# A change to a kernel

A Trainium2 kernel in Tile. Each change is traced through the code before it is run; then its result is given, and at the end why.

## The reference

~~~python
import numpy as np
import jax
import jax.numpy as jnp
def _softmax(x, axis=-1):
    return jax.nn.softmax(x, axis=axis)
def _gelu(x):
    return jax.nn.gelu(x, approximate=True)
def _silu(x):
    return jax.nn.silu(x)
def _sigmoid(x):
    return jax.nn.sigmoid(x)
def _layernorm(x, axis=-1, eps=1e-5):
    m = jnp.mean(x, axis=axis, keepdims=True)
    v = jnp.var(x, axis=axis, keepdims=True)
    return (x - m) / jnp.sqrt(v + eps)
def _scatter_add(tgt, idx, src, axis=0):
    return tgt.at[idx].add(src)
def _segment_sum(src, seg, n):
    return jax.ops.segment_sum(src, seg, n)
kernel_name = 'mk_adj_resnorm_d1_adj_512_30ed13'
def setup_inputs(seed: int = 0):
    np.random.seed(seed)
    _w = jnp.asarray
    def _rec_inputs():
        import jax
        import jax.numpy as jnp
        _gk = jax.random.key(seed)
        x = -0.0002928 + 1 * jax.random.normal(jax.random.fold_in(_gk, 1), (4096, 512), jnp.float32)
        _w = (1.0 + jnp.arange(4096, dtype=jnp.float32)) ** -0.5
        _w = _w / _w.mean()
        _pij = jnp.clip(0.00390625 * _w[:, None] * _w[None, :], 0.0, 1.0)
        _a = jax.random.uniform(jax.random.fold_in(_gk, 2), (4096, 4096)) < _pij
        _a = jnp.logical_or(_a, jnp.eye(4096, dtype=bool))
        _af = _a.astype(jnp.float32)
        _af = _af * jax.random.uniform(jax.random.fold_in(_gk, 3), (4096, 4096), jnp.float32, 0.05, 1e+09)
        adj = _af
        return x, adj
    x, adj = _rec_inputs()
    def _L0_gnn_setup():
        import jax, jax.numpy as jnp
        import numpy as np
        N_HEADS = 4
        N_HIDDEN = 512
        SLOPE = 0.01
        NEG = -1000000000.0
        key = jax.random.key(seed)
        k1, k2, k3, k4 = jax.random.split(key, 4)
        N, F_IN = (8192, 512)
        h = jax.random.normal(k1, (N, F_IN), dtype=jnp.float32)
        W = jax.random.normal(k2, (F_IN, N_HIDDEN * N_HEADS), dtype=jnp.float32) * 0.05
        a = jax.random.normal(k3, (N_HEADS, 2 * N_HIDDEN, 1), dtype=jnp.float32) * 0.05
        adj_mat = jnp.where(jax.random.uniform(k4, (N, N)) < 0.01, 0.0, NEG).astype(jnp.float32)
        return {'h': h, 'adj_mat': adj_mat, 'W': W, 'a': a}
    _L0_gnn_all = _L0_gnn_setup()
    _L0_gnn_in = {k: v for k, v in _L0_gnn_all.items() if k in ('W', 'a', )}
    del _L0_gnn_all
    return {
        "x": x,
        "adj": adj,
        "L0_gnn_W": _L0_gnn_in["W"],
        "L0_gnn_a": _L0_gnn_in["a"],
    }
def reference(x, adj, L0_gnn_W, L0_gnn_a):
    import jax
    import jax.numpy as jnp
    def _L0_gnn_ref(h, adj_mat, W, a):
        import jax, jax.numpy as jnp
        import numpy as np
        N_HEADS = 4
        N_HIDDEN = 512
        SLOPE = 0.01
        NEG = -1000000000.0
        N = h.shape[0]
        ht = (h @ W).reshape(N, N_HEADS, N_HIDDEN).transpose(1, 0, 2)
        a_src = a[:, :N_HIDDEN, 0]
        a_dst = a[:, N_HIDDEN:, 0]
        src = jnp.einsum('hnd,hd->hn', ht, a_src)
        dst = jnp.einsum('hnd,hd->hn', ht, a_dst)
        e = jax.nn.leaky_relu(src[:, :, None] + dst[:, None, :], SLOPE) + adj_mat[None]
        att = jax.nn.softmax(e, axis=-1)
        h_prime = jnp.einsum('hij,hjd->hid', att, ht)
        return h_prime.mean(axis=0)
    x = _layernorm(x + _L0_gnn_ref(x, adj, L0_gnn_W, L0_gnn_a), axis=-1)
    return x
~~~

## The kernel

This version passes the check below.

~~~python
from contextlib import ExitStack
import concourse.bass as bass
import concourse.tile as tile
from concourse import mybir
from concourse.bass import ds, ts
from concourse.masks import make_identity
from concourse._compat import with_exitstack
F32 = mybir.dt.float32
U32 = mybir.dt.uint32
I32 = mybir.dt.int32
AF = mybir.ActivationFunctionType
OP = mybir.AluOpType
AX = mybir.AxisListType
SLOPE = 0.01
EPS = 1e-5
LOWEST = -3.4028234663852886e38
HINTED = tuple(getattr(mybir.EngineType, name) for name in ("PE", "Activation", "DVE", "Pool"))
P = 128
C = 512
E = 32
E_EARLY = 16
E_LAST = 64
EARLY = 18
LAST = 4
@with_exitstack
def gat_resnorm_kernel(
    ctx: ExitStack,
    tc: tile.TileContext,
    x: bass.AP,
    adj: bass.AP,
    W: bass.AP,
    a: bass.AP,
    out: bass.AP,
):
    nc = tc.nc
    N, D = x.shape
    H = a.shape[0]
    KB = D // P
    NB = N // P
    ctx.enter_context(tc.manual_schedule())
    keep = ctx.enter_context(tc.tile_pool(name="keep", bufs=1))
    ident = keep.tile([P, P], F32, name="ident")
    v = keep.tile([P, KB, 2 * H], F32, name="v")
    n_bad = keep.tile([1, NB], I32, name="n_bad")
    any_bad = keep.tile([1, 1], I32, name="any_bad")
    leading_rows(tc, x, adj, W, a, out, ident, v, n_bad, any_bad)
    flag = nc.values_load(any_bad[0:1, 0:1], min_val=0, max_val=N)
    with tc.If(flag > 0, preferred_fallthrough_block=True, label="general"):
        general(tc, x, adj, W, out, ident, v, n_bad)
@with_exitstack
def leading_rows(ctx, tc, x, adj, W, a, out, ident, v, n_bad, any_bad):
    nc = tc.nc
    N, D = x.shape
    H = a.shape[0]
    KB, NB = D // P, N // P
    AHEAD = 5
    Q = 4
    PIECES = 4
    LATE = NB - Q
    BEHIND = LATE - Q
    once = ctx.enter_context(tc.tile_pool(name="once", bufs=1))
    adj_pool = ctx.enter_context(tc.tile_pool(name="adj_pool", bufs=AHEAD + 1))
    y_pool = ctx.enter_context(tc.tile_pool(name="y_pool", bufs=4))
    lead_pool = ctx.enter_context(tc.tile_pool(name="lead_pool", bufs=1))
    LEADS = (8, 8, LAST)
    small = ctx.enter_context(tc.tile_pool(name="small", bufs=5))
    rows = ctx.enter_context(tc.tile_pool(name="rows", bufs=2))
    psum = ctx.enter_context(tc.tile_pool(name="psum", bufs=4, space=bass.MemoryType.PSUM))
    adj_rows = adj.rearrange("(p nb) m -> nb p m", nb=NB)
    spans = ((E_EARLY, 0, EARLY), (E, EARLY, NB - LAST), (E_LAST, NB - LAST, NB))
    adj_segs = {e: adj.rearrange("n (s e) -> (n s) e", e=e) for e, _, _ in spans}
    x_rows = x.rearrange("(p nb) d -> p nb d", nb=NB)
    out_rows = out.rearrange("(p nb) d -> p nb d", nb=NB)
    w_blocks = W.rearrange("(p kb) (h d) -> p (kb h) d", p=P, h=H)
    once.tile([P, 24], F32, name="pad")
    hold = once.tile([P, NB, D], F32, name="hold")
    w_at = NB - KB * H
    w_sum = once.tile([P, KB, D], F32, name="w_sum")
    a_rows = once.tile([2 * H, D], F32, name="a_rows")
    once.tile([P, 32], F32, name="pad_end")
    adj_t = {}
    def pieces(ib):
        return PIECES if ib == NB - 1 else 2 if ib >= LATE else 1
    def load_adj(ib):
        if 0 <= ib < NB:
            t = adj_t[ib] = adj_pool.tile([P, N], F32, name="adj_t")
            n = pieces(ib)
            for k in range(n):
                nc.sync.dma_start(t[:, ts(k, N // n)], adj_rows[ib][:, ts(k, N // n)])
    def load_x(lo, n):
        nc.sync.dma_start(hold[:, ds(lo, n), :], x_rows[:, ds(lo, n), :])
    def load_w(kb, n):
        nc.sync.dma_start(hold[:, ds(w_at + kb * H, n * H), :], w_blocks[:, ds(kb * H, n * H), :])
    load_adj(0)
    for s in range(2):
        for h in range(0, H, H // 2):
            nc.scalar.dma_start(
                a_rows[ds(s * H + h, H // 2), :], a[ds(h, H // 2), ts(s, D), :].rearrange("h d o -> h (d o)")
            )
    for kb in range(0, KB, 2):
        load_w(kb, 2)
        load_adj(kb // 2 + 1)
    for ib in range(KB // 2 + 1, AHEAD):
        load_adj(ib)
    load_x(0, Q)
    make_identity(nc, ident)
    first = once.tile([P, NB], U32, name="first")
    for e, lo, hi in spans:
        nc.gpsimd.iota(
            first[:, lo:hi], pattern=[[N // e, hi - lo]], base=lo * N // e, channel_multiplier=NB * N // e
        )
    ones = once.tile([P, P], F32, name="ones")
    nc.gpsimd.memset(ones, 1.0)
    width = once.tile([P, len(spans)], U32, name="width")
    for k, (e, _, _) in enumerate(spans):
        nc.gpsimd.iota(width[:, k : k + 1], pattern=[[0, 1]], base=e, channel_multiplier=0)
    power = once.tile([P, 3], F32, name="power")
    nc.gpsimd.memset(power, -0.5)
    eps = once.tile([P, 1], F32, name="eps")
    nc.gpsimd.memset(eps, EPS)
    top = once.tile([P, NB, 8], F32, name="top")
    inner = once.tile([P, NB, 8], F32, name="inner")
    xx = once.tile([P, NB], F32, name="xx")
    nm = once.tile([P, NB], F32, name="nm")
    sd = once.tile([P, NB], F32, name="sd")
    lead_by = once.tile([P, 1], F32, name="lead_by")
    def span_of(ib):
        return next(k for k, (_, lo, hi) in enumerate(spans) if lo <= ib < hi)
    seg_of, at_of, lead_of, y_t, yt_of, o_ps = {}, {}, {}, {}, {}, {}
    def segment_maxima(ib, lo, hi):
        e = spans[span_of(ib)][0]
        if lo == 0:
            seg_of[ib] = small.tile([P, N // e], F32, name=f"seg{e}", bufs=2)
        n = max(pieces(ib), 2)
        for k in range(lo * n // PIECES, hi * n // PIECES):
            nc.vector.tensor_reduce(
                seg_of[ib][:, ts(k, N // e // n)],
                adj_t[ib][:, ts(k, N // n)].rearrange("p (s e) -> p s e", e=e), axis=AX.X, op=OP.max,
            )
    def find_segment(ib):
        seg = seg_of.pop(ib)
        nc.vector.max(out=top[:, ib, :], in_=seg)
        at = at_of[ib] = small.tile([P, 8], U32, name="at")
        nc.vector.max_index(at, top[:, ib, :], seg)
        if ib < NB - 1:
            fetch_segment(ib)
    def fetch_segment(ib):
        at = at_of.pop(ib)
        row = small.tile([P, 1], U32, name="row")
        nc.gpsimd.tensor_tensor(row, at[:, 0:1], first[:, ib : ib + 1], op=OP.add)
        k = span_of(ib)
        e = spans[k][0]
        lead = lead_pool.tile([P, e], F32, name=f"lead{e}", bufs=LEADS[k])
        nc.gpsimd.indirect_dma_start(
            out=lead, out_offset=None, in_=adj_segs[e],
            in_offset=bass.IndirectOffsetOnAxis(ap=row[:, :1], axis=0),
        )
        lead_of[ib] = lead
        if ib < NB - 1:
            start = at_of[ib] = small.tile([P, 1], U32, name="start")
            nc.gpsimd.tensor_tensor(start, at[:, 0:1], width[:, k : k + 1], op=OP.mult)
    def gather_rows(ib, col):
        y = y_t[ib] = y_pool.tile([P, D], F32, name="y")
        nc.gpsimd.indirect_dma_start(
            out=y, out_offset=None, in_=x,
            in_offset=bass.IndirectOffsetOnAxis(ap=col[:, :1], axis=0),
        )
    def find_inner(ib):
        nc.vector.max(out=inner[:, ib, :], in_=lead_of[ib])
    def find_column(ib):
        if ib < BEHIND:
            find_inner(ib)
        within = small.tile([P, 8], U32, name="within")
        nc.vector.max_index(within, top[:, ib, :], lead_of[ib])
        col = small.tile([P, 1], U32, name="col")
        nc.gpsimd.tensor_tensor(col, at_of.pop(ib), within[:, 0:1], op=OP.add)
        gather_rows(ib, col)
    def find_column_in_row(ib):
        col = small.tile([P, 8], U32, name="col")
        nc.vector.max_index(col, top[:, ib, :], adj_t[ib])
        gather_rows(ib, col)
    def turn(ib):
        y = y_t.pop(ib)
        tp = psum.tile([P, KB, P], F32, name="tp", bufs=2)
        for kb in range(KB):
            nc.tensor.transpose(tp[:, kb, :], y[:, ds(kb, P, KB)], ident)
        yt = yt_of[ib] = rows.tile([P, KB, P], F32, name="yt")
        nc.scalar.copy(yt, tp)
    def residual(ib):
        start = ib not in o_ps
        if start:
            o_ps[ib] = psum.tile([P, D], F32, name="o")
        nc.tensor.matmul(o_ps[ib], ident, hold[:, ib, :], start=start, stop=False)
    def products(ib, lo=0, hi=KB):
        start = ib not in o_ps
        if start:
            o_ps[ib] = psum.tile([P, D], F32, name="o")
        for kb in range(lo, hi):
            nc.tensor.matmul(
                o_ps[ib], yt_of[ib][:, kb, :], w_sum[:, kb, :],
                start=(start and kb == 0), stop=(kb == KB - 1),
            )
    def row_norm(ib):
        sq = rows.tile([P, D], F32, name="sq")
        nc.scalar.activation(sq, hold[:, ib, :], AF.Square, accum_out=xx[:, ib : ib + 1])
    def put_by(ib):
        if ib == BEHIND:
            o_ps["by"] = adj_pool.tile([P, N // D, D], F32, name="adj_t")
        nc.scalar.copy(o_ps["by"][:, ib - BEHIND, :], o_ps.pop(ib))
    def add_x(engine, ib):
        o = o_ps[ib] = o_ps["by"][:, ib - BEHIND, :]
        engine.tensor_add(o, o, hold[:, ib, :])
    def stats(ib):
        o, i = o_ps[ib], slice(ib, ib + 1)
        sq = rows.tile([P, D], F32, name="sq")
        nc.scalar.activation(sq, o, AF.Identity, scale=-1.0 / D, accum_out=nm[:, i])
        sq = rows.tile([P, D], F32, name="sq")
        nc.scalar.activation(sq, o, AF.Square, bias=nm[:, i], accum_out=sd[:, i])
    def rstd(i):
        nc.gpsimd.tensor_scalar(sd[:, i], sd[:, i], 1.0 / D, EPS, op0=OP.mult, op1=OP.add)
        nc.gpsimd.tensor_tensor(sd[:, i], sd[:, i], power[:, : i.stop - i.start], op=OP.pow)
        nc.gpsimd.tensor_mul(nm[:, i], nm[:, i], sd[:, i])
    def finish(ib):
        i = slice(ib, ib + 1)
        nc.scalar.activation(hold[:, ib, :], o_ps.pop(ib), AF.Identity, bias=nm[:, i], scale=sd[:, i])
    def residual_in_halves(ib):
        o_ps[ib] = [psum.tile([P, D // 2], F32, name="o") for _ in range(2)]
        for k, o in enumerate(o_ps[ib]):
            nc.tensor.matmul(o, ident, hold[:, ib, ts(k, D // 2)], start=True, stop=False)
    def products_of_half(ib, k):
        for kb in range(KB):
            nc.tensor.matmul(
                o_ps[ib][k], yt_of[ib][:, kb, :], w_sum[:, kb, ts(k, D // 2)],
                start=False, stop=(kb == KB - 1),
            )
    mean_var, rt = {}, {}
    def moments(ib):
        if ib < NB - 1:
            st = small.tile([P, nc.vector.BN_STATS_DIM], F32, name="st", bufs=2)
            nc.vector.bn_stats(st, o_ps[ib])
        else:
            st = halves_st
        mv = mean_var[ib] = small.tile([P, nc.vector.BN_AGGR_DIM], F32, name="mv", bufs=3)
        nc.vector.bn_aggr(mv, st)
        r = rt[ib] = sd[:, ib : ib + 1]
        nc.scalar.activation(r, mv[:, 1:2], AF.Sqrt, bias=eps)
    def factor(ib, shift=False):
        nc.vector.reciprocal(rt[ib], rt[ib])
        if shift:
            nc.vector.scalar_tensor_tensor(
                nm[:, ib : ib + 1], mean_var[ib][:, 0:1], -1.0, rt[ib], op0=OP.mult, op1=OP.mult
            )
    def normalise(ib, o, columns=slice(0, D)):
        nc.vector.tensor_scalar(
            hold[:, ib, columns], o, mean_var[ib][:, 0:1], rt[ib], op0=OP.subtract, op1=OP.mult
        )
    halves_st = once.tile([P, 2, nc.vector.BN_STATS_DIM], F32, name="halves_st")
    def stats_of_half(ib, k):
        nc.vector.bn_stats(halves_st[:, k, :], o_ps[ib][k])
    def finish_in_halves(ib):
        halves, i = o_ps.pop(ib), slice(ib, ib + 1)
        normalise(ib, halves[0], slice(0, D // 2))
        nc.scalar.activation(hold[:, ib, D // 2 :], halves[1], AF.Identity, bias=nm[:, i], scale=sd[:, i])
    def store(queue, lo, n):
        queue.dma_start(out_rows[:, ds(lo, n), :], hold[:, ds(lo, n), :])
    def mean_of_heads(kb):
        o = psum.tile([P, D], F32, name="o")
        for h in range(H):
            nc.tensor.matmul(o, ident, hold[:, w_at + kb * H + h, :], start=(h == 0), stop=(h == H - 1))
        nc.scalar.activation(w_sum[:, kb, :], o, AF.Copy, scale=1.0 / H)
    at_d = once.tile([P, KB, 2 * H], F32, name="at_d")
    vn = once.tile([P, 1], F32, name="vn")
    pv = psum.tile([P, KB, 2 * H], F32, name="pv", bufs=1)
    def turn_a():
        tp = psum.tile([P, KB, P], F32, name="tp", bufs=2)
        for k in range(KB):
            nc.tensor.transpose(tp[:, k, : 2 * H], a_rows[:, ts(k, P)], ident[: 2 * H, : 2 * H])
        nc.scalar.copy(at_d, tp[:, :, : 2 * H])
    def turn_w(kb, h):
        tp = psum.tile([P, KB, P], F32, name="tp", bufs=2)
        for k in range(KB):
            nc.tensor.transpose(tp[:, k, :], hold[:, w_at + kb * H + h, ts(k, P)], ident)
        wt = rows.tile([P, KB, P], F32, name="wt")
        nc.scalar.copy(wt, tp)
        return wt
    def head_vector(kb, h, wt):
        for k in range(KB):
            nc.tensor.matmul(
                pv[:, kb, h : 2 * H : H], wt[:, k, :], at_d[:, k, h : 2 * H : H],
                start=(k == 0), stop=(k == KB - 1),
            )
    def head_norms():
        nc.vector.tensor_copy(v, pv)
        vv = once.tile([P, KB, 2 * H], F32, name="vv")
        nc.vector.tensor_mul(vv, v, v)
        pn = psum.tile([P, KB, 2 * H], F32, name="px", bufs=1)
        nc.tensor.matmul(pn, ones, vv, start=True, stop=True)
        n2 = once.tile([P, 2 * H], F32, name="n2")
        nc.vector.tensor_reduce(n2, pn.rearrange("p k c -> p c k"), axis=AX.X, op=OP.add)
        nc.scalar.activation(n2, n2, AF.Sqrt)
        both = once.tile([P, H], F32, name="both")
        nc.vector.tensor_add(both, n2[:, :H], n2[:, H:])
        nc.vector.tensor_reduce(vn, both, axis=AX.X, op=OP.max)
    xg = once.tile([1, 1], F32, name="xg")
    of_bound = {}
    def bound(part):
        if part == 0:
            xm = once.tile([P, 1], F32, name="xm")
            nc.vector.tensor_reduce(xm, xx, axis=AX.X, op=OP.max)
            px = of_bound[0] = psum.tile([1, P], F32, name="px", bufs=1)
            nc.tensor.transpose(px, xm, ident)
        elif part == 1:
            nc.vector.tensor_reduce(xg, of_bound[0], axis=AX.X, op=OP.max)
        elif part == 2:
            pb = of_bound[2] = psum.tile([P, 1], F32, name="px", bufs=1)
            nc.tensor.matmul(pb, ones[0:1, :], xg, start=True, stop=True)
        else:
            nc.vector.tensor_mul(lead_by, of_bound[2], vn)
            nc.vector.tensor_scalar(lead_by, lead_by, 1.05, 110.0, op0=OP.mult, op1=OP.add)
    gap = once.tile([P, NB], F32, name="gap")
    def test():
        a1 = top[:, :, 0]
        nc.vector.tensor_tensor(gap, top[:, :, 1], inner[:, :, 1], op=OP.max)
        size = once.tile([P, NB], F32, name="size")
        nc.vector.scalar_tensor_tensor(size, a1, -1.0, a1, op0=OP.mult, op1=OP.max)
        nc.vector.tensor_sub(gap, a1, gap)
        nc.vector.tensor_scalar(size, size, -(2.0 ** -22), lead_by, op0=OP.mult, op1=OP.subtract)
        nc.vector.scalar_tensor_tensor(gap, gap, 0.9999, size, op0=OP.mult, op1=OP.add)
        nc.vector.tensor_scalar(gap, gap, 0.0, None, op0=OP.is_gt)
    def count():
        pg = psum.tile([1, NB], F32, name="px", bufs=1)
        nc.tensor.matmul(pg, ones[:, 0:1], gap, start=True, stop=True)
        return pg
    def report(pg):
        nc.vector.tensor_scalar(n_bad, pg, -1.0, float(P), op0=OP.mult, op1=OP.add)
        total = once.tile([1, 1], F32, name="total")
        nc.vector.tensor_reduce(total, pg, axis=AX.X, op=OP.add)
        nc.vector.tensor_scalar(any_bad, total, -1.0, float(N), op0=OP.mult, op1=OP.add)
    x_at = {Q - 1: (Q, 2 * Q), 3 * Q - 1: (3 * Q, Q), 4 * Q - 1: (4 * Q, 2 * Q)}
    vectors = [(kb, h) for kb in range(KB) for h in range(H)]
    vectors_at = {t: 2 if t < 3 else 1 for t in range(1, 15)}
    COLUMN, PROJECT, STATS, FINISH = 2, 3, 4, 6
    for t in range(NB):
        if t == NB // 2:
            tc.mark_branch_hint_location("general", engines=HINTED)
        if t in x_at:
            load_x(*x_at[t])
        if t + AHEAD == NB - 1:
            load_x(LATE, Q)
        load_adj(t + AHEAD)
        middle = 1 if t == NB - 1 else 2
        segment_maxima(t, 0, middle)
        if t >= COLUMN:
            find_column(t - COLUMN)
        segment_maxima(t, middle, PIECES)
        pair = FINISH <= t < BEHIND + FINISH and t % 2 == 0
        if pair:
            rstd(slice(t - FINISH, t - FINISH + 2))
        if t == NB - 1:
            for ib in (BEHIND, BEHIND + 2):
                load_x(ib, 2)
        find_segment(t)
        if t < 2:
            mean_of_heads(t)
        elif t == 2:
            mean_of_heads(2)
            mean_of_heads(3)
        if t == 0:
            turn_a()
        turned = [(*vectors[0], turn_w(*vectors.pop(0))) for _ in range(vectors_at.get(t, 0))]
        if t == 16:
            head_norms()
        ib = t - PROJECT
        if t == NB - 1:
            for late in range(LATE, NB):
                row_norm(late)
        if t == NB - 2:
            residual(LATE)
            residual(LATE + 1)
        if ib >= 0:
            turn(ib)
            if ib > BEHIND:
                products(ib - 1, KB - 1, KB)
            if ib < BEHIND:
                residual(ib)
        for some in turned:
            head_vector(*some)
        if ib >= 0:
            products(ib, 0, KB if ib < BEHIND else KB - 1)
        if t >= BEHIND + STATS:
            put_by(t - STATS)
        elif t >= STATS:
            stats(t - STATS)
            row_norm(t - STATS)
        if pair:
            finish(t - FINISH)
            finish(t - FINISH + 1)
    for ib in range(BEHIND, LATE):
        row_norm(ib)
    nc.scalar.activation(xx, xx, AF.Sqrt)
    for ib in range(0, 2 * Q, Q):
        store(nc.sync, ib, Q)
    for ib in range(2 * Q, 4 * Q, 2):
        store(nc.sync, ib, 2)
    for ib in range(4 * Q, BEHIND, Q):
        store(nc.sync, ib, Q)
    add_x(nc.gpsimd, BEHIND)
    find_column(NB - 2)
    fetch_segment(NB - 1)
    add_x(nc.gpsimd, BEHIND + 1)
    find_column_in_row(NB - 1)
    add_x(nc.gpsimd, BEHIND + 2)
    products(LATE, KB - 1, KB)
    turn(NB - 3)
    residual_in_halves(NB - 1)
    products(NB - 3, 0, 1)
    stats(BEHIND)
    bound(0)
    moments(LATE)
    bound(1)
    products(NB - 3, 1, KB - 1)
    bound(2)
    stats(BEHIND + 1)
    factor(LATE)
    normalise(LATE, o_ps.pop(LATE))
    for ib in range(BEHIND, NB):
        find_inner(ib)
    bound(3)
    test()
    turn(NB - 2)
    stats(BEHIND + 2)
    rstd(slice(BEHIND, BEHIND + 3))
    products(NB - 3, KB - 1, KB)
    pg = count()
    products(NB - 2, 0, KB - 1)
    report(pg)
    moments(NB - 3)
    factor(NB - 3)
    normalise(NB - 3, o_ps.pop(NB - 3))
    turn(NB - 1)
    products(NB - 2, KB - 1, KB)
    add_x(nc.vector, LATE - 1)
    finish(BEHIND)
    finish(BEHIND + 1)
    moments(LATE - 1)
    finish(BEHIND + 2)
    products_of_half(NB - 1, 0)
    products_of_half(NB - 1, 1)
    nc.vector.tensor_add(hold[:, NB - 2, :], o_ps[NB - 2], hold[:, NB - 2, :])
    o_ps[NB - 2] = hold[:, NB - 2, :]
    moments(NB - 2)
    factor(LATE - 1, shift=True)
    finish(LATE - 1)
    stats_of_half(NB - 1, 0)
    factor(NB - 2)
    normalise(NB - 2, o_ps.pop(NB - 2))
    stats_of_half(NB - 1, 1)
    moments(NB - 1)
    factor(NB - 1, shift=True)
    finish_in_halves(NB - 1)
    for ib, n in ((LATE, 2), (BEHIND, 2), (BEHIND + 2, 2), (NB - 2, 1)):
        store(nc.sync, ib, n)
    store(nc.sync, NB - 1, 1)
@with_exitstack
def general(ctx, tc, x, adj, W, out, ident, v, n_bad):
    nc = tc.nc
    N, D = x.shape
    KB, NB, NCH, Q = D // P, N // P, N // C, C // P
    H = v.shape[2] // 2
    const = ctx.enter_context(tc.tile_pool(name="const", bufs=1))
    x_sb = const.tile([P, NB, D], F32, name="x_sb")
    dst_b = const.tile([P, H, N], F32, name="dst_b")
    src = const.tile([P, NB, H], F32, name="src")
    w_sb = const.tile([P, KB, H * D], F32, name="w_sb")
    x_blocks = x.rearrange("(nb p) d -> p nb d", p=P)
    w_blocks = W.rearrange("(kb p) m -> p kb m", p=P)
    with ExitStack() as pre:
        sd_all = pre.enter_context(tc.tile_pool(name="all", bufs=1)).tile([2 * H, N], F32, name="sd_all")
        two = pre.enter_context(tc.tile_pool(name="two", bufs=2))
        pps = pre.enter_context(tc.tile_pool(name="pps", bufs=2, space=bass.MemoryType.PSUM))
        for g in range(NCH):
            nc.gpsimd.dma_start(x_sb[:, ts(g, Q), :], x_blocks[:, ts(g, Q), :])
        for kb in range(KB):
            nc.gpsimd.dma_start(w_sb[:, kb, :], w_blocks[:, kb, :])
        for g in range(NCH):
            xT = two.tile([P, KB, C], F32, name="xT")
            for q in range(Q):
                ps = pps.tile([P, KB, P], F32, name="ps_x")
                for kb in range(KB):
                    nc.tensor.transpose(ps[:, kb, :], x_sb[:, g * Q + q, ds(kb, P, KB)], ident)
                nc.scalar.copy(xT[:, :, ts(q, P)], ps)
            ps = pps.tile([2 * H, C], F32, name="ps_sd")
            for kb in range(KB):
                nc.tensor.matmul(ps, v[:, kb, :], xT[:, kb, :], start=(kb == 0), stop=(kb == KB - 1))
            sd = sd_all[:, ts(g, C)]
            nc.vector.tensor_copy(sd, ps)
            for h in range(H):
                pb = pps.tile([P, C], F32, name="ps_b")
                one_hot = ident[: 2 * H, H + h : H + h + 1].to_broadcast([2 * H, P])
                nc.tensor.matmul(pb, one_hot, sd, start=True, stop=True)
                nc.vector.tensor_copy(dst_b[:, h, ts(g, C)], pb)
        for g in range(NCH):
            pt = pps.tile([P, Q, 2 * H], F32, name="ps_s")
            for q in range(Q):
                rows_of = sd_all[:, ds(g * Q + q, P, NB)]
                nc.tensor.transpose(pt[:, q, :], rows_of, ident[: 2 * H, : 2 * H])
            nc.vector.tensor_copy(src[:, ts(g, Q), :], pt[:, :, :H])
    score = ctx.enter_context(tc.tile_pool(name="score", bufs=1))
    turned = ctx.enter_context(tc.tile_pool(name="turned", bufs=2))
    stat = ctx.enter_context(tc.tile_pool(name="stat", bufs=2))
    psum = ctx.enter_context(tc.tile_pool(name="psum_g", bufs=2, space=bass.MemoryType.PSUM))
    def block(ib):
        src_i = stat.tile([P, H], F32, name="src_i", bufs=1)
        nc.vector.tensor_copy(src_i, src[:, ds(ib, 1), :].rearrange("p o h -> p (o h)"))
        held = psum.tile([P, D], F32, name="o_ps", bufs=1)
        adj_t = score.tile([P, N], F32, name="adj_g")
        nc.gpsimd.dma_start(adj_t, adj[ds(ib, P, NB), :])
        for h in range(H):
            s = score.tile([P, N], F32, name="s")
            nc.scalar.activation(s, dst_b[:, h, :], AF.Identity, bias=src_i[:, h : h + 1])
            nc.vector.scalar_tensor_tensor(s, s, SLOPE, s, op0=OP.mult, op1=OP.max)
            m = stat.tile([P, 1], F32, name="m")
            nc.vector.tensor_tensor_reduce(
                out=s, in0=s, in1=adj_t, scale=1.0, scalar=LOWEST, op0=OP.add, op1=OP.max, accum_out=m
            )
            nc.vector.tensor_scalar_mul(m, m, -1.0)
            z = stat.tile([P, 1], F32, name="z")
            nc.scalar.activation(s, s, AF.Exp, bias=m, accum_out=z)
            y_ps = psum.tile([P, D], F32, name="y_ps")
            for c in range(NCH):
                ps = psum.tile([P, Q, P], F32, name="pt_ps")
                for q in range(Q):
                    nc.tensor.transpose(ps[:, q, :], s[:, ds(c * C + q * P, P)], ident)
                pt = turned.tile([P, Q, P], F32, name="pt")
                (nc.scalar.copy if c % 2 else nc.vector.tensor_copy)(pt, ps)
                for q in range(Q):
                    nc.tensor.matmul(
                        y_ps, pt[:, q, :], x_sb[:, c * Q + q, :],
                        start=(c == 0 and q == 0), stop=(c == NCH - 1 and q == Q - 1),
                    )
            nc.vector.tensor_scalar_mul(z, z, float(H))
            nc.vector.reciprocal(z, z)
            y = turned.tile([P, D], F32, name="y_g")
            nc.vector.tensor_scalar_mul(y, y_ps, z)
            ps = psum.tile([P, Q, P], F32, name="pt_ps")
            for q in range(Q):
                nc.tensor.transpose(ps[:, q, :], y[:, ts(q, P)], ident)
            yt = turned.tile([P, KB, P], F32, name="pt")
            nc.scalar.copy(yt, ps)
            for kb in range(KB):
                nc.tensor.matmul(
                    held, yt[:, kb, :], w_sb[:, kb, ts(h, D)],
                    start=(h == 0 and kb == 0), stop=(h == H - 1 and kb == KB - 1),
                )
        r = turned.tile([P, D], F32, name="y_g")
        nc.gpsimd.dma_start(r, x[ds(ib, P, NB), :])
        nc.vector.tensor_add(r, r, held)
        st = stat.tile([P, nc.vector.BN_STATS_DIM], F32, name="st_g")
        nc.vector.bn_stats(st, r)
        mv = stat.tile([P, nc.vector.BN_AGGR_DIM], F32, name="mv_g")
        nc.vector.bn_aggr(mv, st)
        sd = stat.tile([P, 1], F32, name="sd_g")
        nc.vector.tensor_scalar_add(sd, mv[:, 1:2], EPS)
        nc.scalar.activation(sd, sd, AF.Sqrt)
        nc.vector.reciprocal(sd, sd)
        nc.vector.tensor_scalar(r, r, mv[:, 0:1], sd, op0=OP.subtract, op1=OP.mult)
        nc.gpsimd.dma_start(out[ds(ib, P, NB), :], r)
    with tc.For_i(0, NB, 1) as ib:
        of_block = stat.tile([1, 1], I32, name="of_block", bufs=1)
        nc.vector.tensor_copy(of_block, n_bad[0:1, ds(ib, 1)])
        here = nc.values_load(of_block[0:1, 0:1], min_val=0, max_val=P)
        with tc.If(here > 0):
            block(ib)
_INS = ['x', 'adj', 'L0_gnn_W', 'L0_gnn_a']
_OUTS = [((4096, 512), 'float32')]
def kernel(**inputs):
    import numpy as _np
    import concourse.bacc as _bacc
    import concourse.tile as _tile
    from concourse import mybir as _mybir
    from concourse.bass_utils import run_bass_kernel_spmd as _run
    nc = _bacc.Bacc("TRN2", target_bir_lowering=False, num_devices=1)
    arrays, args = {}, []
    for name in _INS:
        a = _np.ascontiguousarray(inputs[name])
        arrays[f"in_{name}_dram"] = a
        args.append(nc.dram_tensor(f"in_{name}_dram", a.shape, _mybir.dt.from_np(a.dtype), kind="ExternalInput").ap())
    for i, (shape, dtype) in enumerate(_OUTS):
        dt = _mybir.dt.from_np(_np.dtype(dtype))
        args.append(nc.dram_tensor(f"out_{i}_dram", shape, dt, kind="ExternalOutput").ap())
    with _tile.TileContext(nc) as tc:
        gat_resnorm_kernel(tc, *args)
    r = _run(nc, [arrays], core_ids=[0])
    got = tuple(r.results[0][f"out_{i}_dram"] for i in range(len(_OUTS)))
    return got[0]
~~~

## The check

Each version is built for the chip and then run in the instruction-level simulator with its race detector on. The run must end, and the outputs must be finite and agree with the reference within bounds. A version can fail by a data race, a semaphore race, a deadlock, NaN or inf, wrong values, a read of memory that it has not written, or a refusal by the build. The simulator fills memory that was never written with NaN and refuses most reads of bytes that still belong to an earlier tile. Tile gives a tile its slot at its first write; tiles of one tag take their slots in the order in which the code first writes them, while other ready work may be reordered; a deadlock over slots is found when the kernel is built.

## Change 1, to the kernel above

~~~diff
--- before.py
+++ after.py
@@ -6,6 +6,7 @@
 from concourse.masks import make_identity
 from concourse._compat import with_exitstack
 F32 = mybir.dt.float32
+BF16 = mybir.dt.bfloat16
 U32 = mybir.dt.uint32
 I32 = mybir.dt.int32
 AF = mybir.ActivationFunctionType
@@ -22,6 +23,8 @@
 E_LAST = 64
 EARLY = 18
 LAST = 4
+SKIP = 8192
+TABLED = range(1, 28)
 @with_exitstack
 def gat_resnorm_kernel(
     ctx: ExitStack,
@@ -40,19 +43,19 @@
     ctx.enter_context(tc.manual_schedule())
     keep = ctx.enter_context(tc.tile_pool(name="keep", bufs=1))
     ident = keep.tile([P, P], F32, name="ident")
-    v = keep.tile([P, KB, 2 * H], F32, name="v")
     n_bad = keep.tile([1, NB], I32, name="n_bad")
     any_bad = keep.tile([1, 1], I32, name="any_bad")
-    leading_rows(tc, x, adj, W, a, out, ident, v, n_bad, any_bad)
+    leading_rows(tc, x, adj, W, a, out, ident, n_bad, any_bad)
     flag = nc.values_load(any_bad[0:1, 0:1], min_val=0, max_val=N)
     with tc.If(flag > 0, preferred_fallthrough_block=True, label="general"):
-        general(tc, x, adj, W, out, ident, v, n_bad)
+        general(tc, x, adj, W, a, out, ident, n_bad)
 @with_exitstack
-def leading_rows(ctx, tc, x, adj, W, a, out, ident, v, n_bad, any_bad):
+def leading_rows(ctx, tc, x, adj, W, a, out, ident, n_bad, any_bad):
     nc = tc.nc
     N, D = x.shape
     H = a.shape[0]
     KB, NB = D // P, N // P
+    RB = NB - 1
     AHEAD = 5
     Q = 4
     PIECES = 4
@@ -66,11 +69,11 @@
     small = ctx.enter_context(tc.tile_pool(name="small", bufs=5))
     rows = ctx.enter_context(tc.tile_pool(name="rows", bufs=2))
     psum = ctx.enter_context(tc.tile_pool(name="psum", bufs=4, space=bass.MemoryType.PSUM))
-    adj_rows = adj.rearrange("(p nb) m -> nb p m", nb=NB)
+    adj_rows = adj[P:, :].rearrange("(p nb) m -> nb p m", nb=RB)
     spans = ((E_EARLY, 0, EARLY), (E, EARLY, NB - LAST), (E_LAST, NB - LAST, NB))
     adj_segs = {e: adj.rearrange("n (s e) -> (n s) e", e=e) for e, _, _ in spans}
-    x_rows = x.rearrange("(p nb) d -> p nb d", nb=NB)
-    out_rows = out.rearrange("(p nb) d -> p nb d", nb=NB)
+    x_rows = x[P:, :].rearrange("(p nb) d -> p nb d", nb=RB)
+    out_rows = out[P:, :].rearrange("(p nb) d -> p nb d", nb=RB)
     w_blocks = W.rearrange("(p kb) (h d) -> p (kb h) d", p=P, h=H)
     once.tile([P, 24], F32, name="pad")
     hold = once.tile([P, NB, D], F32, name="hold")
@@ -86,9 +89,14 @@
             t = adj_t[ib] = adj_pool.tile([P, N], F32, name="adj_t")
             n = pieces(ib)
             for k in range(n):
-                nc.sync.dma_start(t[:, ts(k, N // n)], adj_rows[ib][:, ts(k, N // n)])
+                rows_of = adj_rows[ib - 1] if ib else adj[:P, :]
+                nc.sync.dma_start(t[:, ts(k, N // n)], rows_of[:, ts(k, N // n)])
     def load_x(lo, n):
-        nc.sync.dma_start(hold[:, ds(lo, n), :], x_rows[:, ds(lo, n), :])
+        if lo == 0:
+            nc.sync.dma_start(hold[:, 0, :], x[:P, :])
+            lo, n = 1, n - 1
+        if n:
+            nc.sync.dma_start(hold[:, ds(lo, n), :], x_rows[:, ds(lo - 1, n), :])
     def load_w(kb, n):
         nc.sync.dma_start(hold[:, ds(w_at + kb * H, n * H), :], w_blocks[:, ds(kb * H, n * H), :])
     load_adj(0)
@@ -100,14 +108,19 @@
     for kb in range(0, KB, 2):
         load_w(kb, 2)
         load_adj(kb // 2 + 1)
+    load_x(0, 1)
     for ib in range(KB // 2 + 1, AHEAD):
         load_adj(ib)
-    load_x(0, Q)
+    load_x(1, Q - 1)
     make_identity(nc, ident)
     first = once.tile([P, NB], U32, name="first")
     for e, lo, hi in spans:
+        if lo == 0:
+            nc.gpsimd.iota(first[:, 0:1], pattern=[[0, 1]], base=0, channel_multiplier=N // e)
+            lo = 1
         nc.gpsimd.iota(
-            first[:, lo:hi], pattern=[[N // e, hi - lo]], base=lo * N // e, channel_multiplier=NB * N // e
+            first[:, lo:hi], pattern=[[N // e, hi - lo]], base=(P + lo - 1) * N // e,
+            channel_multiplier=RB * N // e,
         )
     ones = once.tile([P, P], F32, name="ones")
     nc.gpsimd.memset(ones, 1.0)
@@ -118,6 +131,14 @@
     nc.gpsimd.memset(power, -0.5)
     eps = once.tile([P, 1], F32, name="eps")
     nc.gpsimd.memset(eps, EPS)
+    zero = once.tile([P, 1], F32, name="zero")
+    nc.gpsimd.memset(zero, 0.0)
+    nth = once.tile([P, 1], I32, name="nth")
+    nc.gpsimd.iota(nth, pattern=[[0, 1]], base=0, channel_multiplier=-1)
+    minus = once.tile([P, 1], F32, name="minus")
+    nc.gpsimd.tensor_copy(minus, nth)
+    ident_b = once.tile([P, P], BF16, name="ident_b")
+    nc.gpsimd.tensor_copy(ident_b, ident)
     top = once.tile([P, NB, 8], F32, name="top")
     inner = once.tile([P, NB, 8], F32, name="inner")
     xx = once.tile([P, NB], F32, name="xx")
@@ -127,6 +148,7 @@
     def span_of(ib):
         return next(k for k, (_, lo, hi) in enumerate(spans) if lo <= ib < hi)
     seg_of, at_of, lead_of, y_t, yt_of, o_ps = {}, {}, {}, {}, {}, {}
+    low_of, pick_of = {}, {}
     def segment_maxima(ib, lo, hi):
         e = spans[span_of(ib)][0]
         if lo == 0:
@@ -159,12 +181,28 @@
         if ib < NB - 1:
             start = at_of[ib] = small.tile([P, 1], U32, name="start")
             nc.gpsimd.tensor_tensor(start, at[:, 0:1], width[:, k : k + 1], op=OP.mult)
+    def clear_rows(ib):
+        y = y_t[ib] = y_pool.tile([P, D], F32, name="y")
+        nc.scalar.copy(y, zero.to_broadcast([P, D]))
     def gather_rows(ib, col):
-        y = y_t[ib] = y_pool.tile([P, D], F32, name="y")
+        if ib not in TABLED:
+            y = y_t[ib] = y_pool.tile([P, D], F32, name="y")
+            nc.gpsimd.indirect_dma_start(
+                out=y, out_offset=None, in_=x,
+                in_offset=bass.IndirectOffsetOnAxis(ap=col[:, :1], axis=0),
+            )
+            return
+        away = small.tile([P, 1], U32, name="away")
+        nc.gpsimd.tensor_scalar(away, col, float(P), float(SKIP), op0=OP.is_lt, op1=OP.mult)
+        there = small.tile([P, 1], U32, name="there")
+        nc.gpsimd.tensor_tensor(there, col, away, op=OP.add)
         nc.gpsimd.indirect_dma_start(
-            out=y, out_offset=None, in_=x,
-            in_offset=bass.IndirectOffsetOnAxis(ap=col[:, :1], axis=0),
+            out=y_t[ib], out_offset=None, in_=x,
+            in_offset=bass.IndirectOffsetOnAxis(ap=there[:, :1], axis=0),
+            bounds_check=N - 1, oob_is_err=False,
         )
+        low = low_of[ib] = small.tile([P, 1], BF16, name="low")
+        nc.gpsimd.tensor_scalar(low, col, float(P), None, op0=OP.min)
     def find_inner(ib):
         nc.vector.max(out=inner[:, ib, :], in_=lead_of[ib])
     def find_column(ib):
@@ -179,13 +217,15 @@
         col = small.tile([P, 8], U32, name="col")
         nc.vector.max_index(col, top[:, ib, :], adj_t[ib])
         gather_rows(ib, col)
-    def turn(ib):
-        y = y_t.pop(ib)
+    def turned_rows(y):
         tp = psum.tile([P, KB, P], F32, name="tp", bufs=2)
         for kb in range(KB):
             nc.tensor.transpose(tp[:, kb, :], y[:, ds(kb, P, KB)], ident)
-        yt = yt_of[ib] = rows.tile([P, KB, P], F32, name="yt")
+        yt = rows.tile([P, KB, P], F32, name="yt")
         nc.scalar.copy(yt, tp)
+        return yt
+    def turn(ib):
+        yt_of[ib] = turned_rows(y_t.pop(ib))
     def residual(ib):
         start = ib not in o_ps
         if start:
@@ -200,6 +240,34 @@
                 o_ps[ib], yt_of[ib][:, kb, :], w_sum[:, kb, :],
                 start=(start and kb == 0), stop=(kb == KB - 1),
             )
+    z = [once.tile([P, D], BF16, name=f"z{k}") for k in range(3)]
+    def fill_table():
+        yt = turned_rows(hold[:, 0, :])
+        o = psum.tile([P, D], F32, name="o")
+        for kb in range(KB):
+            nc.tensor.matmul(o, yt[:, kb, :], w_sum[:, kb, :], start=(kb == 0), stop=(kb == KB - 1))
+        left = rows.tile([P, D], F32, name="left")
+        nc.scalar.copy(left, o)
+        for k in range(3):
+            nc.scalar.copy(z[k], left)
+            if k < 2:
+                rest = rows.tile([P, D], F32, name="left")
+                nc.gpsimd.tensor_sub(rest, left, z[k])
+                left = rest
+    def spread(ib):
+        where = psum.tile([P, P], F32, name="where", bufs=1)
+        nc.tensor.matmul(where, low_of.pop(ib).to_broadcast([P, P]), ident_b, start=True, stop=True)
+        off = rows.tile([P, P], F32, name="off")
+        nc.scalar.activation(off, where, AF.Square, bias=minus)
+        pick = pick_of[ib] = rows.tile([P, P], BF16, name="pick")
+        nc.scalar.activation(pick, off, AF.Relu, bias=1.0, scale=-1.0)
+    def from_table(ib):
+        start = ib not in o_ps
+        if start:
+            o_ps[ib] = psum.tile([P, D], F32, name="o")
+        pick = pick_of.pop(ib)
+        for k in range(3):
+            nc.tensor.matmul(o_ps[ib], pick, z[k], start=(start and k == 0), stop=False)
     def row_norm(ib):
         sq = rows.tile([P, D], F32, name="sq")
         nc.scalar.activation(sq, hold[:, ib, :], AF.Square, accum_out=xx[:, ib : ib + 1])
@@ -262,41 +330,35 @@
         normalise(ib, halves[0], slice(0, D // 2))
         nc.scalar.activation(hold[:, ib, D // 2 :], halves[1], AF.Identity, bias=nm[:, i], scale=sd[:, i])
     def store(queue, lo, n):
-        queue.dma_start(out_rows[:, ds(lo, n), :], hold[:, ds(lo, n), :])
+        if lo == 0:
+            queue.dma_start(out[:P, :], hold[:, 0, :])
+            lo, n = 1, n - 1
+        queue.dma_start(out_rows[:, ds(lo - 1, n), :], hold[:, ds(lo, n), :])
     def mean_of_heads(kb):
         o = psum.tile([P, D], F32, name="o")
         for h in range(H):
             nc.tensor.matmul(o, ident, hold[:, w_at + kb * H + h, :], start=(h == 0), stop=(h == H - 1))
         nc.scalar.activation(w_sum[:, kb, :], o, AF.Copy, scale=1.0 / H)
-    at_d = once.tile([P, KB, 2 * H], F32, name="at_d")
     vn = once.tile([P, 1], F32, name="vn")
-    pv = psum.tile([P, KB, 2 * H], F32, name="pv", bufs=1)
-    def turn_a():
-        tp = psum.tile([P, KB, P], F32, name="tp", bufs=2)
-        for k in range(KB):
-            nc.tensor.transpose(tp[:, k, : 2 * H], a_rows[:, ts(k, P)], ident[: 2 * H, : 2 * H])
-        nc.scalar.copy(at_d, tp[:, :, : 2 * H])
-    def turn_w(kb, h):
-        tp = psum.tile([P, KB, P], F32, name="tp", bufs=2)
-        for k in range(KB):
-            nc.tensor.transpose(tp[:, k, :], hold[:, w_at + kb * H + h, ts(k, P)], ident)
-        wt = rows.tile([P, KB, P], F32, name="wt")
-        nc.scalar.copy(wt, tp)
-        return wt
-    def head_vector(kb, h, wt):
-        for k in range(KB):
-            nc.tensor.matmul(
-                pv[:, kb, h : 2 * H : H], wt[:, k, :], at_d[:, k, h : 2 * H : H],
-                start=(k == 0), stop=(k == KB - 1),
-            )
+    ww = once.tile([P, KB * H], F32, name="ww")
+    aa = once.tile([2 * H, 1], F32, name="aa")
+    def square_sum_of_w(k):
+        sq = rows.tile([P, D], F32, name="sq")
+        nc.scalar.activation(sq, hold[:, w_at + k, :], AF.Square, accum_out=ww[:, k : k + 1])
+    def square_sums_of_a():
+        sq = rows.tile([P, D], F32, name="sq")
+        nc.scalar.activation(sq[: 2 * H, :], a_rows, AF.Square, accum_out=aa)
     def head_norms():
-        nc.vector.tensor_copy(v, pv)
-        vv = once.tile([P, KB, 2 * H], F32, name="vv")
-        nc.vector.tensor_mul(vv, v, v)
-        pn = psum.tile([P, KB, 2 * H], F32, name="px", bufs=1)
-        nc.tensor.matmul(pn, ones, vv, start=True, stop=True)
+        each = once.tile([2 * H, 2 * H], F32, name="each")
+        nc.vector.tensor_scalar_mul(each, ident[: 2 * H, : 2 * H], aa)
+        pw = psum.tile([P, KB * H + 2 * H], F32, name="px", bufs=1)
+        nc.tensor.matmul(pw[:, : KB * H], ones, ww, start=True, stop=True)
+        nc.tensor.matmul(pw[:, KB * H :], ones[: 2 * H, :], each, start=True, stop=True)
+        w2 = once.tile([P, H], F32, name="w2")
+        nc.vector.tensor_reduce(w2, pw[:, : KB * H].rearrange("p (k h) -> p h k", h=H), axis=AX.X, op=OP.add)
         n2 = once.tile([P, 2 * H], F32, name="n2")
-        nc.vector.tensor_reduce(n2, pn.rearrange("p k c -> p c k"), axis=AX.X, op=OP.add)
+        for s in range(2):
+            nc.vector.tensor_mul(n2[:, ts(s, H)], pw[:, ds(KB * H + s * H, H)], w2)
         nc.scalar.activation(n2, n2, AF.Sqrt)
         both = once.tile([P, H], F32, name="both")
         nc.vector.tensor_add(both, n2[:, :H], n2[:, H:])
@@ -337,8 +399,8 @@
         nc.vector.tensor_reduce(total, pg, axis=AX.X, op=OP.add)
         nc.vector.tensor_scalar(any_bad, total, -1.0, float(N), op0=OP.mult, op1=OP.add)
     x_at = {Q - 1: (Q, 2 * Q), 3 * Q - 1: (3 * Q, Q), 4 * Q - 1: (4 * Q, 2 * Q)}
-    vectors = [(kb, h) for kb in range(KB) for h in range(H)]
-    vectors_at = {t: 2 if t < 3 else 1 for t in range(1, 15)}
+    squares = list(range(KB * H))
+    squares_at = {t: 2 if t < 5 else 1 for t in range(3, 15)}
     COLUMN, PROJECT, STATS, FINISH = 2, 3, 4, 6
     for t in range(NB):
         if t == NB // 2:
@@ -365,9 +427,9 @@
         elif t == 2:
             mean_of_heads(2)
             mean_of_heads(3)
+            fill_table()
         if t == 0:
-            turn_a()
-        turned = [(*vectors[0], turn_w(*vectors.pop(0))) for _ in range(vectors_at.get(t, 0))]
+            square_sums_of_a()
         if t == 16:
             head_norms()
         ib = t - PROJECT
@@ -378,15 +440,18 @@
             residual(LATE)
             residual(LATE + 1)
         if ib >= 0:
+            if ib in TABLED:
+                spread(ib)
             turn(ib)
             if ib > BEHIND:
                 products(ib - 1, KB - 1, KB)
             if ib < BEHIND:
                 residual(ib)
-        for some in turned:
-            head_vector(*some)
-        if ib >= 0:
+            if ib in TABLED:
+                from_table(ib)
             products(ib, 0, KB if ib < BEHIND else KB - 1)
+        for _ in range(squares_at.get(t, 0)):
+            square_sum_of_w(squares.pop(0))
         if t >= BEHIND + STATS:
             put_by(t - STATS)
         elif t >= STATS:
@@ -395,6 +460,8 @@
         if pair:
             finish(t - FINISH)
             finish(t - FINISH + 1)
+        if t in TABLED:
+            clear_rows(t)
     for ib in range(BEHIND, LATE):
         row_norm(ib)
     nc.scalar.activation(xx, xx, AF.Sqrt)
@@ -462,11 +529,12 @@
         store(nc.sync, ib, n)
     store(nc.sync, NB - 1, 1)
 @with_exitstack
-def general(ctx, tc, x, adj, W, out, ident, v, n_bad):
+def general(ctx, tc, x, adj, W, a, out, ident, n_bad):
     nc = tc.nc
     N, D = x.shape
     KB, NB, NCH, Q = D // P, N // P, N // C, C // P
-    H = v.shape[2] // 2
+    RB = NB - 1
+    H = a.shape[0]
     const = ctx.enter_context(tc.tile_pool(name="const", bufs=1))
     x_sb = const.tile([P, NB, D], F32, name="x_sb")
     dst_b = const.tile([P, H, N], F32, name="dst_b")
@@ -475,19 +543,42 @@
     x_blocks = x.rearrange("(nb p) d -> p nb d", p=P)
     w_blocks = W.rearrange("(kb p) m -> p kb m", p=P)
     with ExitStack() as pre:
-        sd_all = pre.enter_context(tc.tile_pool(name="all", bufs=1)).tile([2 * H, N], F32, name="sd_all")
+        alone = pre.enter_context(tc.tile_pool(name="all", bufs=1))
+        sd_all = alone.tile([2 * H, N], F32, name="sd_all")
+        v = alone.tile([P, KB, 2 * H], F32, name="v")
+        a_rows = alone.tile([2 * H, D], F32, name="a_rows_g")
+        at_d = alone.tile([P, KB, 2 * H], F32, name="at_d")
         two = pre.enter_context(tc.tile_pool(name="two", bufs=2))
         pps = pre.enter_context(tc.tile_pool(name="pps", bufs=2, space=bass.MemoryType.PSUM))
         for g in range(NCH):
             nc.gpsimd.dma_start(x_sb[:, ts(g, Q), :], x_blocks[:, ts(g, Q), :])
         for kb in range(KB):
             nc.gpsimd.dma_start(w_sb[:, kb, :], w_blocks[:, kb, :])
+        for s in range(2):
+            nc.gpsimd.dma_start(a_rows[ts(s, H), :], a[:, ts(s, D), :].rearrange("h d o -> h (d o)"))
+        ps = pps.tile([P, KB, P], F32, name="ps_x")
+        for k in range(KB):
+            nc.tensor.transpose(ps[:, k, : 2 * H], a_rows[:, ts(k, P)], ident[: 2 * H, : 2 * H])
+        nc.scalar.copy(at_d, ps[:, :, : 2 * H])
+        for kb in range(KB):
+            for h in range(H):
+                ps = pps.tile([P, KB, P], F32, name="ps_x")
+                for k in range(KB):
+                    nc.tensor.transpose(ps[:, k, :], w_sb[:, kb, ds(h * D + k * P, P)], ident)
+                wt = two.tile([P, KB, P], F32, name="wt")
+                nc.scalar.copy(wt, ps)
+                pv = pps.tile([P, 2], F32, name="ps_s")
+                for k in range(KB):
+                    nc.tensor.matmul(
+                        pv, wt[:, k, :], at_d[:, k, h : 2 * H : H], start=(k == 0), stop=(k == KB - 1)
+                    )
+                nc.vector.tensor_copy(v[:, kb, h : 2 * H : H], pv)
         for g in range(NCH):
             xT = two.tile([P, KB, C], F32, name="xT")
             for q in range(Q):
                 ps = pps.tile([P, KB, P], F32, name="ps_x")
                 for kb in range(KB):
-                    nc.tensor.transpose(ps[:, kb, :], x_sb[:, g * Q + q, ds(kb, P, KB)], ident)
+                    nc.tensor.transpose(ps[:, kb, :], x_sb[:, g * Q + q, ts(kb, P)], ident)
                 nc.scalar.copy(xT[:, :, ts(q, P)], ps)
             ps = pps.tile([2 * H, C], F32, name="ps_sd")
             for kb in range(KB):
@@ -499,22 +590,21 @@
                 one_hot = ident[: 2 * H, H + h : H + h + 1].to_broadcast([2 * H, P])
                 nc.tensor.matmul(pb, one_hot, sd, start=True, stop=True)
                 nc.vector.tensor_copy(dst_b[:, h, ts(g, C)], pb)
-        for g in range(NCH):
-            pt = pps.tile([P, Q, 2 * H], F32, name="ps_s")
-            for q in range(Q):
-                rows_of = sd_all[:, ds(g * Q + q, P, NB)]
-                nc.tensor.transpose(pt[:, q, :], rows_of, ident[: 2 * H, : 2 * H])
-            nc.vector.tensor_copy(src[:, ts(g, Q), :], pt[:, :, :H])
+        for ib in range(NB):
+            pt = pps.tile([P, 2 * H], F32, name="ps_s")
+            rows_of = sd_all[:, ds(P + ib - 1, P, RB)] if ib else sd_all[:, :P]
+            nc.tensor.transpose(pt, rows_of, ident[: 2 * H, : 2 * H])
+            nc.vector.tensor_copy(src[:, ib, :], pt[:, :H])
     score = ctx.enter_context(tc.tile_pool(name="score", bufs=1))
     turned = ctx.enter_context(tc.tile_pool(name="turned", bufs=2))
     stat = ctx.enter_context(tc.tile_pool(name="stat", bufs=2))
     psum = ctx.enter_context(tc.tile_pool(name="psum_g", bufs=2, space=bass.MemoryType.PSUM))
-    def block(ib):
+    def block(src_of, adj_of, x_of, out_of):
         src_i = stat.tile([P, H], F32, name="src_i", bufs=1)
-        nc.vector.tensor_copy(src_i, src[:, ds(ib, 1), :].rearrange("p o h -> p (o h)"))
+        nc.vector.tensor_copy(src_i, src_of.rearrange("p o h -> p (o h)"))
         held = psum.tile([P, D], F32, name="o_ps", bufs=1)
         adj_t = score.tile([P, N], F32, name="adj_g")
-        nc.gpsimd.dma_start(adj_t, adj[ds(ib, P, NB), :])
+        nc.gpsimd.dma_start(adj_t, adj_of)
         for h in range(H):
             s = score.tile([P, N], F32, name="s")
             nc.scalar.activation(s, dst_b[:, h, :], AF.Identity, bias=src_i[:, h : h + 1])
@@ -553,7 +643,7 @@
                     start=(h == 0 and kb == 0), stop=(h == H - 1 and kb == KB - 1),
                 )
         r = turned.tile([P, D], F32, name="y_g")
-        nc.gpsimd.dma_start(r, x[ds(ib, P, NB), :])
+        nc.gpsimd.dma_start(r, x_of)
         nc.vector.tensor_add(r, r, held)
         st = stat.tile([P, nc.vector.BN_STATS_DIM], F32, name="st_g")
         nc.vector.bn_stats(st, r)
@@ -564,13 +654,17 @@
         nc.scalar.activation(sd, sd, AF.Sqrt)
         nc.vector.reciprocal(sd, sd)
         nc.vector.tensor_scalar(r, r, mv[:, 0:1], sd, op0=OP.subtract, op1=OP.mult)
-        nc.gpsimd.dma_start(out[ds(ib, P, NB), :], r)
-    with tc.For_i(0, NB, 1) as ib:
+        nc.gpsimd.dma_start(out_of, r)
+    here = nc.values_load(n_bad[0:1, 0:1], min_val=0, max_val=P)
+    with tc.If(here > 0):
+        block(src[:, 0:1, :], adj[:P, :], x[:P, :], out[:P, :])
+    with tc.For_i(0, RB, 1) as ib:
         of_block = stat.tile([1, 1], I32, name="of_block", bufs=1)
-        nc.vector.tensor_copy(of_block, n_bad[0:1, ds(ib, 1)])
+        nc.vector.tensor_copy(of_block, n_bad[:, 1:][0:1, ds(ib, 1)])
         here = nc.values_load(of_block[0:1, 0:1], min_val=0, max_val=P)
         with tc.If(here > 0):
-            block(ib)
+            rows_of = ds(ib, P, RB)
+            block(src[:, 1:, :][:, ds(ib, 1), :], adj[P:, :][rows_of, :], x[P:, :][rows_of, :], out[P:, :][rows_of, :])
 _INS = ['x', 'adj', 'L0_gnn_W', 'L0_gnn_a']
 _OUTS = [((4096, 512), 'float32')]
 def kernel(**inputs):
~~~

### Trace

1. Hunks in diff order.
 - Constants: `BF16`, `SKIP = 8192`, `TABLED = range(1, 28)`.
 - `v` leaves `keep`; `leading_rows` and `general` change signature.
 - Row mapping: block 0 is rows 0..127, block ib is row 128 + 31p + ib-1. This touches `adj_rows`, `x_rows`, `out_rows`, `load_adj`, `load_x`, `store` and `first`.
 - `load_x(0, 1)` moves earlier.
 - New `once` tiles: `zero`, `nth`, `minus`, `ident_b`, `z0..z2`, `ww`, `aa`, `each`, `w2`. `at_d` and `vv` go.
 - `clear_rows` and the bounded gather touch tag `y` and new `small` tags `away`, `there`, `low`.
 - `turned_rows`, `fill_table`, `spread`, `from_table` touch tags `left`, `off`, `pick` and PSUM tag `where`. PSUM tag `pv` goes.
 - `head_norms` is rebuilt on `ww` and `aa`; schedule `squares_at` replaces `vectors_at`.
 - `general` computes `v` itself and splits block 0 from the loop.

2. Row mapping. For ib=1, p=0 the row is 128; for ib=31, p=127 it is 128+3937+30=4095. `first` for e=16, ib=0 uses multiplier 256, so it is 256p. For ib=1 the base is (128+1-1)*256 and the multiplier 31*256, giving (128+31p)*256. At ib=18, e=32 the base is 145*128, which is row 145 = 128+17. These agree. `store(nc.sync, 0, 4)` writes block 0 and then `lo=1, n=3`; later stores use `lo - 1`. `load_x(0, 1)` leaves n=0 and `if n:` stops it; `load_x(1, 3)` takes x blocks 0..2. The mapping closes.

3. PSUM banks. Before: `o` 4, `tp` 2, `pv` 1, `px` 1 = 8. After: `o` 4, `tp` 2, `px` 1, `where` 1 = 8. `pw` is 24 floats, in one bank. Its two matmuls have disjoint columns and each is a complete group, so a second bit clear loses no data, as the Trainium skill's PSUM page says that only bits are cleared.

4. SBUF in the leading part, padded to 32 bytes. `once` comes to 83296: `hold` 65536, `w_sum` 8192, `z` 3072, `a_rows` 2048, `top`+`inner` 2048, `ones` 512, `ident_b` 256, and 1632 of smaller tiles. `adj_pool` is 6*16384=98304, `y` 8192, leads 2560. `small` is 3584+8*160+64+96=5024. `rows` is `yt` 4096, `sq` 4096, `left` 4096, `off` 1024, `pick` 512 = 13824. `keep` is 512+128+32=672. The total is 211872. Against about 212,800 this leaves about 950 bytes. It fits on this count, though tightly.

5. Slots of tag `y`, four of them. First writes: y1 (end of t=1), y0 (gather at t=2), y2 (end of t=2), y3 (t=3), y4 (t=4). y4 takes y0's slot, turned at t=3. y5 at t=5 takes y1's slot; `turn(1)` runs in t=4, before `clear_rows(4)`. At t=27 y27 is cleared after `turn(24)`. y28 is first written at t=30 in the gather, with y25 and y26 already turned. Does some instruction wait for a later one? None found: the reader always stands above the clearing copy.

6. Bounded gather. For col=5, `away`=8192 and `there`=8197, above `bounds_check=N - 1`, so the row is skipped and the zeros of `clear_rows` stay. For col=300, `away`=0 and the row is fetched. The read in `turn` therefore meets written bytes either way. `low` is min(col,128), and 128 is exact in bf16.

7. Selection. `where[m,n]` = sum over k of low[k]*ident_b[k,n] = low[n]. `off` = (low[n]-m)^2 using `minus` = -m, and `pick` = relu(1-off), which is 1 only where m=low[n]. `low`=128 selects no row. `pick` as stationary gives z[low[n]] at output row n. Three bf16 parts carry about 24 bits of x@W. `from_table` follows `residual` for ib<24 with start False. For ib=24..27 it opens the group with `start and k == 0`, and `products` then sees ib already in `o_ps`. Both operands of each added matmul are bf16. GpSimd writes only SBUF here. Values close.

8. `fill_table` runs at t=2 after `mean_of_heads(3)`, so all four `w_sum` blocks exist, and `hold[:, 0, :]` is loaded by `load_x(0, 1)`. First use of `z` outside `fill_table` is `from_table(1)` at t=4. `left`, two slots: the second and third values are each written after the previous one's readers are issued. Closed.

9. `head_norms` inputs. `aa` is written at t=0 by `square_sums_of_a` over all 8 rows. Who writes each column of `ww`? Only `accum_out=ww[:, k : k + 1]` in `square_sum_of_w`, called by `for _ in range(squares_at.get(t, 0)): square_sum_of_w(squares.pop(0))`. `squares = list(range(KB * H))` has 16 entries. `squares_at = {t: 2 if t < 5 else 1 for t in range(3, 15)}` gives:
 - t=3: k=0,1
 - t=4: k=2,3
 - t=5: k=4
 - t=10: k=9
 - t=14: k=13
 The sum is 2+2+10 = 14.

10. Does that count disagree with the passing code by design? There `2 if t < 3 else 1 for t in range(1, 15)` gave 4+12=16, matching 16 vectors. Here 14 of 16 are popped, and k=14 and k=15 stay in `squares`. From t=15 on `get(t, 0)` is 0. No memset covers `ww` and no other line writes it. So columns 14 and 15 are never written.

11. The read: at t=16, `nc.tensor.matmul(pw[:, : KB * H], ones, ww, start=True, stop=True)` takes all 16 columns of `ww`. Columns 14 and 15 are kb=3, h=2 and h=3. This holds on every schedule, because it is a missing write and not an ordering. Those bytes hold the simulator's NaN fill. If the run went on, `pw[:, 14:16]` would be NaN in all partitions, `w2[:, 2:4]` too, then `n2` and `both`, and possibly `vn` and `lead_by` through the max. The NaN is a consequence of the unwritten read.

12. `hold` under W. `load_x(16, 8)` at t=15 follows the last square at t=14 and the norm path reads no W afterwards, so there is no ordering fault there.

13. `general`. `ps_x`, `ps_sd`, `ps_b`, `ps_s` at two buffers fill 8 banks. The pre phase holds 64+64+0.5+32 KiB in `const`, 16+2+0.25 in `all`, 16+4 in `two`: 198.75 KiB, plus 672 bytes of `keep`. This fits. `v` uses rows kb*128+p of W and `xT` now uses `ts(kb, P)`, which match. `sd_all[:, ds(P + ib - 1, P, RB)]` for ib=31 ends at 158+127*31=4095, in range. `n_bad[:, 1:]` with ib 0..30 covers blocks 1..31. Nothing fails here.

14. Weighing. The remaining suspicions closed, the narrowest being the roughly 950 bytes of SBUF slack. The one certain fault is step 10: two columns of `ww` have no writer and are read by the norm matmul at t=16. The forecast is a read of memory never written; the next nearest label is NaN on the way, which is the same event.

Verdict before the run: it reads memory that it has not written, or goes out of bounds (chance of passing: 3 in 100).

### Result

The version read memory that it had not written, or went out of bounds.

~~~text
RuntimeError: Attempt to read data for sbuf tensor ww_145 (id: 37) accessed memory that's partially uninitialized
~~~

## Trying a fix

Steps 9 to 11 found it. Tensor `ww_145` (id: 37) is the tile `ww`; "partially uninitialized" matches columns 14 and 15 of 16, which `squares_at`, allowing 14 calls, never fills before `head_norms`. The schedule has to supply 16 calls by t=14.

~~~diff
--- before.py
+++ after.py
@@ -401,5 +401,5 @@
     x_at = {Q - 1: (Q, 2 * Q), 3 * Q - 1: (3 * Q, Q), 4 * Q - 1: (4 * Q, 2 * Q)}
     squares = list(range(KB * H))
-    squares_at = {t: 2 if t < 5 else 1 for t in range(3, 15)}
+    squares_at = {t: 2 if t < 7 else 1 for t in range(3, 15)}
     COLUMN, PROJECT, STATS, FINISH = 2, 3, 4, 6
     for t in range(NB):
~~~

Two calls at each of t=3..6 and one at each of t=7..14 give 8+8=16, so every column is written before t=16 and every W block is read before `load_x(16, 8)` at t=15. No tile or byte is added. The remaining risk is a later fault, hidden so far, in `head_norms`, in the looser bound of `lead_by` or in the late blocks; the build has already passed, which weighs for success. Chance of passing: 87 in 100.

The patched version passed the check.

The run confirms that sixteen calls fill `ww` and that no fault which the check can see lay behind the first; the patched version was not run on a chip. The patch cures the fault: it supplies the missing writes, adds no wait for its own sake and gives up no part of the change. It puts two squares instead of one at t=5 and t=6. The try's "by t=14" is stricter than needed: squares of columns 14 and 15 at t=15 would still stand before `head_norms` at t=16, and `load_x(16, 8)` replaces only blocks 16 to 23 of `hold`, which are the sources of columns 0 to 7.

## Why change 1 failed

The rule is the check's own: memory may not be read before it is written. The counts come from the code. Before the change, `vectors_at` issued every pair in `vectors`, so `head_norms` copied a `pv` whose columns all had a writer.

A chip would be harmed too. Whatever bytes lie in the two columns enter `w2`, `vn` and `lead_by`, so `test` compares against a bound with no meaning for two heads. Whether these inputs would then give wrong output was not tested.

The trace in hindsight. The forecast was right, by the real cause. Steps 9, 10 and 11 decided it, and they hold.

Step 8 is false in "the second and third values are each written after the previous one's readers are issued". Each `rest` is written by `nc.gpsimd.tensor_sub(rest, left, z[k])`, which itself reads the previous value. The third is safe because the first value's readers, whose slot it takes, come earlier. Step 7's "Both operands of each added matmul are bf16" holds only for `spread` and `from_table`: the added matmuls of `fill_table` and `head_norms` have both operands in F32, so no dtypes are mixed there either.

The patched version changes only the count, so in the simulator its pass also settles the doubts over the skipped gather (step 6) and `spread` (step 7); those over SBUF space (step 4) and `y` slots (step 5) were settled when the kernel was built. The path through `general` is not shown to have run.

To carry over. When a schedule table spreads the writes of a tile's columns over loop trips, sum the table's entries up to the whole-tile read and compare the sum, times the columns that each call writes, with the number of columns that the read takes. Check as well that each write reads its own source before a load replaces it.
